# Moving the first two query blocks onto the paired attention path and block 0 onto the seven-product projection, with staging moves split per chunk and prologue loads reordered

A Trainium2 kernel in Tile, reviewed for correctness before it was run.

## The reference

~~~python
import numpy as np
import jax
import jax.numpy as jnp
def _softmax(x, axis=-1):
    return jax.nn.softmax(x, axis=axis)
def _gelu(x):
    return jax.nn.gelu(x, approximate=True)
def _silu(x):
    return jax.nn.silu(x)
def _sigmoid(x):
    return jax.nn.sigmoid(x)
def _layernorm(x, axis=-1, eps=1e-05):
    m = jnp.mean(x, axis=axis, keepdims=True)
    v = jnp.var(x, axis=axis, keepdims=True)
    return (x - m) / jnp.sqrt(v + eps)
def _scatter_add(tgt, idx, src, axis=0):
    return tgt.at[idx].add(src)
def _segment_sum(src, seg, n):
    return jax.ops.segment_sum(src, seg, n)
kernel_name = 'mk_pixart_seq_d1_seqx_r2_67aa4b'
def setup_inputs(seed: int=0):
    np.random.seed(seed)
    _w = jnp.asarray
    def _rec_inputs():
        import jax
        import jax.numpy as jnp
        _rk = jax.random.key(seed)
        x = -0.0003929 + 0.9999 * jax.random.normal(jax.random.fold_in(_rk, 1), (16, 1024, 512), jnp.float32)
        _lenS = 1024 - jax.random.randint(jax.random.fold_in(_rk, 7), (16,), 0, max(1, 1024 // 4) + 1, jnp.int32)
        _lenS2 = 64 - jax.random.randint(jax.random.fold_in(_rk, 8), (16,), 0, max(1, 64 // 4) + 1, jnp.int32)
        _ctx_1024P = jax.random.normal(jax.random.fold_in(_rk, 11), (16, 16, 512), jnp.float32)
        _ctx_1024c = jax.random.dirichlet(jax.random.fold_in(_rk, 511), 0.3 * jnp.ones((16,), jnp.float32), (16, 64))
        _ctx_1024t = jnp.einsum('bsk,bkd->bsd', _ctx_1024c, _ctx_1024P)
        _ctx_1024t = _ctx_1024t * jax.lax.rsqrt(jnp.mean(jnp.square(_ctx_1024t)) + 1e-12) * 0.953939
        ctx_1024 = -1.39393e-06 + 0.999914 * (_ctx_1024t + 0.3 * jax.random.normal(jax.random.fold_in(_rk, 611), (16, 64, 512), jnp.float32))
        cond_1024 = -0.00920427 + 1.00102 * jax.random.normal(jax.random.fold_in(_rk, 12), (16, 512), jnp.float32)
        return (x, ctx_1024, cond_1024)
    x, ctx_1024, cond_1024 = _rec_inputs()
    def _L0_xcond_setup():
        import jax, jax.numpy as jnp
        import numpy as np
        EPS = 1e-05
        def _ada_ln(x, c, W_ss, b_ss):
            mu = jnp.mean(x, axis=-1, keepdims=True)
            var = jnp.mean((x - mu) ** 2, axis=-1, keepdims=True)
            h = (x - mu) / jnp.sqrt(var + EPS)
            ss = jax.nn.silu(c) @ W_ss + b_ss
            scale, bias = jnp.split(ss, 2, axis=-1)
            return (1.0 + scale)[:, None, :] * h + bias[:, None, :]
        key = jax.random.key(seed)
        ks = jax.random.split(key, 12)
        B, Lq, Lkv, H = (8, 1024, 256, 512)
        s = 0.02
        return {'x_q': jax.random.normal(ks[0], (B, Lq, H), jnp.float32), 'x_kv': jax.random.normal(ks[1], (B, Lkv, H), jnp.float32), 't_vec': jax.random.normal(ks[2], (B, H), jnp.float32), 'Wq': jax.random.normal(ks[3], (H, H), jnp.float32) * s, 'bq': jnp.zeros((H,), jnp.float32), 'Wkv': jax.random.normal(ks[4], (H, 2 * H), jnp.float32) * s, 'bkv': jnp.zeros((2 * H,), jnp.float32), 'Wp': jax.random.normal(ks[5], (H, H), jnp.float32) * s, 'bp': jnp.zeros((H,), jnp.float32), 'Wss_q': jax.random.normal(ks[6], (H, 2 * H), jnp.float32) * s, 'bss_q': jnp.zeros((2 * H,), jnp.float32), 'Wss_kv': jax.random.normal(ks[7], (H, 2 * H), jnp.float32) * s, 'bss_kv': jnp.zeros((2 * H,), jnp.float32)}
    _L0_xcond_all = _L0_xcond_setup()
    _L0_xcond_in = {k: v for k, v in _L0_xcond_all.items() if k in ('Wq', 'bq', 'Wkv', 'bkv', 'Wp', 'bp', 'Wss_q', 'bss_q', 'Wss_kv', 'bss_kv')}
    del _L0_xcond_all
    return {'x': x, 'ctx_1024': ctx_1024, 'cond_1024': cond_1024, 'L0_xcond_Wq': _L0_xcond_in['Wq'], 'L0_xcond_bq': _L0_xcond_in['bq'], 'L0_xcond_Wkv': _L0_xcond_in['Wkv'], 'L0_xcond_bkv': _L0_xcond_in['bkv'], 'L0_xcond_Wp': _L0_xcond_in['Wp'], 'L0_xcond_bp': _L0_xcond_in['bp'], 'L0_xcond_Wss_q': _L0_xcond_in['Wss_q'], 'L0_xcond_bss_q': _L0_xcond_in['bss_q'], 'L0_xcond_Wss_kv': _L0_xcond_in['Wss_kv'], 'L0_xcond_bss_kv': _L0_xcond_in['bss_kv']}
def reference(x, ctx_1024, cond_1024, L0_xcond_Wq, L0_xcond_bq, L0_xcond_Wkv, L0_xcond_bkv, L0_xcond_Wp, L0_xcond_bp, L0_xcond_Wss_q, L0_xcond_bss_q, L0_xcond_Wss_kv, L0_xcond_bss_kv):
    import jax
    import jax.numpy as jnp
    def _L0_xcond_ref(x_q, x_kv, t_vec, Wq, bq, Wkv, bkv, Wp, bp, Wss_q, bss_q, Wss_kv, bss_kv):
        import jax, jax.numpy as jnp
        import numpy as np
        EPS = 1e-05
        def _ada_ln(x, c, W_ss, b_ss):
            mu = jnp.mean(x, axis=-1, keepdims=True)
            var = jnp.mean((x - mu) ** 2, axis=-1, keepdims=True)
            h = (x - mu) / jnp.sqrt(var + EPS)
            ss = jax.nn.silu(c) @ W_ss + b_ss
            scale, bias = jnp.split(ss, 2, axis=-1)
            return (1.0 + scale)[:, None, :] * h + bias[:, None, :]
        B, Lq, H = x_q.shape
        Lkv = x_kv.shape[1]
        nh = 16
        dh = H // nh
        xq = _ada_ln(x_q, t_vec, Wss_q, bss_q)
        xkv = _ada_ln(x_kv, t_vec, Wss_kv, bss_kv)
        q = (xq @ Wq + bq).reshape(B, Lq, nh, dh)
        kv = (xkv @ Wkv + bkv).reshape(B, Lkv, 2, nh, dh)
        k = kv[:, :, 0]
        v = kv[:, :, 1]
        scores = jnp.einsum('bqhd,bkhd->bhqk', q, k) / jnp.sqrt(jnp.float32(dh))
        attn = jax.nn.softmax(scores, axis=-1)
        out = jnp.einsum('bhqk,bkhd->bqhd', attn, v).reshape(B, Lq, H)
        return x_q + (out @ Wp + bp)
    x = _L0_xcond_ref(x, ctx_1024, cond_1024, L0_xcond_Wq, L0_xcond_bq, L0_xcond_Wkv, L0_xcond_bkv, L0_xcond_Wp, L0_xcond_bp, L0_xcond_Wss_q, L0_xcond_bss_q, L0_xcond_Wss_kv, L0_xcond_bss_kv)
    return x
_drawn_inputs = setup_inputs
def setup_inputs(seed=0):
    import zlib
    import numpy as np
    out = dict(_drawn_inputs(seed))
    spreads = {'L0_xcond_bq': (0.0, 2.0),
     'L0_xcond_bkv': (0.0, 0.1),
     'L0_xcond_bp': (0.0, 0.1),
     'L0_xcond_bss_q': (0.0, 0.8),
     'L0_xcond_bss_kv': (0.0, 0.341)}
    factors = {'L0_xcond_Wq': 6.191, 'L0_xcond_Wss_q': 8.0}
    for name, (base, spread) in spreads.items():
        noise = np.random.default_rng([zlib.crc32(name.encode()), seed]).standard_normal(out[name].shape)
        drawn = base * np.exp(spread * noise) if base else spread * noise
        out[name] = jnp.asarray(drawn.astype(out[name].dtype))
    for name, factor in factors.items():
        out[name] = (out[name] * factor).astype(out[name].dtype)
    return out
~~~

## The kernel before

This version passed the check below.

Parts that the change does not touch are left out, as marked.

~~~python
import math
from contextlib import ExitStack
import concourse.bass as bass
import concourse.tile as tile
from concourse import mybir
from concourse._compat import with_exitstack
from concourse.masks import make_identity
F32 = mybir.dt.float32
AF = mybir.ActivationFunctionType
ALU = mybir.AluOpType
AX = mybir.AxisListType
PSUM = bass.MemoryType.PSUM
P = 128
EPS = 1e-5
@with_exitstack
def cross_attention_block(
    ctx: ExitStack,
    tc: tile.TileContext,
    x: bass.AP,
    context: bass.AP,
    cond: bass.AP,
    w_q: bass.AP,
# ... lines 23 to 32 left out
):
    nc = tc.nc
    B, LQ, H = x.shape
    LKV = context.shape[1]
    NH = 16
    DH = H // NH
    NC = H // P
    HPC = P // DH
    TB = 512
    NT = TB // P
    BPB = LQ // TB
    NB = B * BPB
    NJ = TB // 32
    HK = LKV // 2
    SCALE = 1.0 / math.sqrt(DH)
    assert H == 512 and 2 * LKV == P and BPB == 2 and NC == 4 and HPC == 4 and B == 16
    const = ctx.enter_context(tc.tile_pool(name="const", bufs=1))
    xpool = ctx.enter_context(tc.tile_pool(name="xpool", bufs=2))
    hpool = ctx.enter_context(tc.tile_pool(name="hpool", bufs=1))
    qpool = ctx.enter_context(tc.tile_pool(name="qpool", bufs=2))
    big = ctx.enter_context(tc.tile_pool(name="big", bufs=1))
    rpool = ctx.enter_context(tc.tile_pool(name="rpool", bufs=1))
    opool = ctx.enter_context(tc.tile_pool(name="opool", bufs=1))
    kvpool = ctx.enter_context(tc.tile_pool(name="kvpool", bufs=1))
    wpool = ctx.enter_context(tc.tile_pool(name="wpool", bufs=1))
    dram = ctx.enter_context(tc.tile_pool(name="dram", bufs=2, space=bass.MemoryType.DRAM))
    small = ctx.enter_context(tc.tile_pool(name="small", bufs=3))
    ps_s = ctx.enter_context(tc.tile_pool(name="ps_s", bufs=2, space=PSUM))
    ps_m = ctx.enter_context(tc.tile_pool(name="ps_m", bufs=1, space=PSUM))
# ... lines 62 to 64 left out
    def bank(name, k=None):
# ... lines 66 to 68 left out
        return ps_m.tile([P, TB], F32, tag=f"mm{k}", name=name)
    early = opool.tile([P, NC, TB], F32, tag="ot", name="early").rearrange("p c n -> p (c n)")
    room = [0]
    def early_tile(p, n):
        room[0] += n
        return early[:p, room[0] - n : room[0]]
    c_sb = early_tile(B, H)
    nc.sync.dma_start(c_sb, cond)
    x_tiles, r_tiles = {}, {}
    def rows_of(a, i):
        b, s = divmod(i, BPB)
        return a[b, s * TB : (s + 1) * TB, :].rearrange("(t p) h -> p t h", p=P)
    GROUPS = {"A": 0, "B": 1}
    PER = B // len(GROUPS)
    def load_x(i):
        t = xpool.tile([P, NT, H], F32, tag="x", name=f"x_{i}")
        if i in GROUPS:
            b = GROUPS[i] * PER
            rows = context[b : b + PER].rearrange("b k h -> (b k) h")
            src = rows.rearrange("(t p) h -> p t h", p=P)
        else:
# ... lines 90 to 96 left out
    def load_residual(i):
        tag = "r" if i < NB - 1 else "x"
        r = xpool.tile([P, NT, H], F32, tag=tag, name=f"r_{i}")
        nc.sync.dma_start(r, rows_of(x, i))
        r_tiles[i] = r
    w_ss = {}
    SS_HOMES = {
        ("kv", 0): (big, "big0"),
        ("kv", 1): (big, "big1"),
        ("q", 0): (rpool, "spread"),
        ("q", 1): (qpool, "wq"),
    }
    def load_scale_shift(name, w, j):
        pool, tag = SS_HOMES[name, j]
        t = pool.tile([P, NC, H], F32, tag=tag, name=f"wss_{name}_{j}")
        for h in range(2):
# ... lines 113 to 118 left out
    NBR = 6 * NC
# ... lines 120 to 125 left out
    w_k_sb = big.tile([P, NC, H], F32, tag="big3", name="w_k_sb")
    wv_sums = xpool.tile([P, 4, NC // 2, H // 2], F32, tag="r", name="wv_sums")
    w_v_sb = xpool.tile([P, NC, H], F32, tag="r", name="w_v_sb")
    def load_context_weights(j, m):
        t = (w_k_sb, w_v_sb)[j]
        half = H // 2
# ... lines 132 to 136 left out
    w_q_sb = const.tile([P, NC, H], F32, name="w_q_sb")
    def load_query_weights():
        nc.sync.dma_start(w_q_sb, w_q.rearrange("(c p) o -> p c o", p=P))
    b_v_sb = opool.tile([P, H], F32, tag="s1", name="b_v_sb")
    def load_value_bias():
        b = b_kv[H : 2 * H].rearrange("(o h) -> o h", o=1)
        nc.sync.dma_start(b_v_sb, b.to_broadcast([P, H]))
    b_p_sb = const.tile([P, H], F32, name="b_p_sb")
    w_p_sb = const.tile([P, NC, H], F32, name="w_p_sb")
    def load_projection_bias():
        nc.sync.dma_start(b_p_sb, b_p.rearrange("(o h) -> o h", o=1).to_broadcast([P, H]))
    def load_projection():
        nc.sync.dma_start(w_p_sb, w_p.rearrange("(c p) o -> p c o", p=P))
    load_x("A")
    load_scale_shift("kv", w_ss_kv, 0)
    load_context_weights(0, 0)
    load_scale_shift("kv", w_ss_kv, 1)
    load_context_weights(1, 0)
    load_context_weights(0, 1)
    load_context_weights(1, 1)
    load_value_bias()
    load_x(0)
    load_scale_shift("q", w_ss_q, 0)
    load_scale_shift("q", w_ss_q, 1)
    ident = const.tile([P, P], F32, name="ident")
    make_identity(nc, ident)
    load_biases()
    eps_sb = const.tile([P, 1], F32, name="eps_sb")
    nc.vector.memset(eps_sb, EPS)
    ln_half = const.tile([P, 1], F32, name="ln_half")
    nc.vector.memset(ln_half, -math.log(2.0))
    BW = 32
    WARM = 36
    silu_t = early_tile(P, NC * BW).rearrange("p (c b) -> p c b", c=NC)
    nc.vector.memset(silu_t, 0.0)
    pc = bank("pc", 0)
    for c in range(NC):
        nc.tensor.transpose(
            pc[:, c * B : (c + 1) * B], c_sb[:, c * P : (c + 1) * P], ident[:B, :B]
        )
# ... lines 177 to 182 left out
    bias_t = const.tile([P, NBR], F32, name="bias_t")
    bq_t = bias_t[:, 4 * NC : 5 * NC]
    bk_t = bias_t[:, 5 * NC : 6 * NC]
    def biases():
        pb = bank("pb", 1)
        nc.tensor.transpose(pb[:, :NBR], brow, ident[:NBR, :NBR])
        nc.vector.tensor_copy(bias_t, pb[:, :NBR])
        ones = bias_t[:, : 4 * NC].rearrange("p (n h c) -> p n h c", n=2, h=2)[:, :, 0, :]
# ... lines 191 to 193 left out
    def spare(name, half):
        if half == 0:
            spares[name] = ps_s.tile([P, 2, TB], F32, tag="s", name=name)
        return spares[name][:, half, :]
    def scale_shift_rows(name, h):
        if h == 0:
            pss_tiles[name] = [bank(f"ps{k}_kv", 2 + k) if name == "kv" else spare("ss_q", k) for k in range(2)]
        pss = pss_tiles[name][0]
        for c in range(NC):
            for p in range(NC):
                nc.tensor.matmul(
                    pss[32 * p : 32 * p + 32, h * P : (h + 1) * P],
                    lhsT=silu_t[:, c, :],
                    rhs=w_ss[name, h][:, c, p * P : (p + 1) * P],
                    start=(c == 0),
                    stop=(c == NC - 1),
                    skip_group_check=True,
                )
    ssr = {}
# ... lines 213 to 215 left out
    def scale_shift(name, off, h, n=1):
        rows = ssr.pop((name, h))
        pst = pss_tiles[name][1]
        if h == 0:
            ss[name] = const.tile([P, 2 * NC, BW], F32, name=f"ss_{name}")
        for k in range(n):
            j = h + k
            nc.tensor.transpose(
                pst[:, j * P : (j + 1) * P], rows[:, k * P : (k + 1) * P], ident
            )
# ... lines 226 to 234 left out
    def row_stats(mv, r):
        bs = small.tile([P, 6], F32, tag="bs", name="bs")
        nc.vector.bn_stats(bs, r)
        nc.vector.bn_aggr(mv, bs)
    def rstd_of(mv, n, apart):
        rstd = small.tile([P, 2, n], F32, tag="rstdq", name="rstdq")
        work = small.tile([P, 4, n], F32, tag="workq", name="workq")
# ... lines 242 to 261 left out
    def q_stats(i, ts=range(NT)):
        if ts[0] == 0:
            q_mv[i] = small.tile([P, NT, 2], F32, tag="mvq", name=f"mvq_{i}")
# ... lines 265 to 287 left out
    def turn(i, ts):
        if ts[0] == 0:
            ht_tiles[i] = hpool.tile([P, 4, NC, NT, 32], F32, tag="ht", name=f"ht_{i}")
# ... lines 291 to 297 left out
    def features_tile(i):
        if i in GROUPS:
            pool, tag = (big, "big0") if i == "A" else (qpool, "vb")
            t = pool.tile([P, NC, TB], F32, tag=tag, name=f"xk_{i}", bufs=1)
        else:
            t = qpool.tile([P, 4, NC, NT * 32], F32, tag="xt", name=f"xt_{i}")
        xt_tiles[i] = t
        return t
    def move(i, two=False, ks=range(4)):
        if ks[0] == 0:
            features_tile(i)
# ... lines 309 to 317 left out
    def turned_features(i, t):
        if t == 0:
            features_tile(i)
        if t < 2:
            spares[i, t] = ps_s.tile([P, 2, TB], F32, tag="s", name=f"pxk_{i}_{t}")
# ... lines 323 to 354 left out
    def turned_scaled(c):
# ... lines 356 to 361 left out
        )
    def scale_features(i, cs=range(NC)):
        xt, b = xt_tiles[i], i // BPB
        for c in cs:
# ... lines 366 to 372 left out
    HO, HT, HC = H // 2, TB // 2, NC // 2
# ... lines 374 to 390 left out
    def feature_sums(i, eng=nc.gpsimd, steps=range(4)):
        if i in GROUPS:
            if i not in xsums:
                pool, tag = (big, "big1") if i == "A" else (opool, "ot")
                xsums[i] = pool.tile([P, 4, HC, HT], F32, tag=tag, name=f"xk_sums_{i}")
        else:
            if "q" not in xsums:
                xsums["q"] = qpool.tile([P, 4, 2, HC, P], F32, tag="wq", name="xt_sums")
# ... lines 399 to 409 left out
    CONTEXT_BANKS = {
# ... lines 411 to 427 left out
    def seven(i, name, n, banks):
# ... lines 429 to 434 left out
        for m in range(2):
            for c in range(HC):
# ... lines 437 to 441 left out
                else:
                    lhsT, rhs = a[:, c, m * P : (m + 1) * P], x[:, :, c, :]
                    out_ = out_.rearrange("p (g n) -> p g n", g=2)
                nc.tensor.matmul(
                    out_,
                    lhsT=lhsT,
                    rhs=rhs,
                    start=new and m == 0 and c == 0,
                    stop=c == HC - 1,
                    skip_group_check=True,
                )
    def seed(i, name, banks):
        qa[name, 1] = bank(f"p{name}_{i}_2", banks[1])
        nc.scalar.copy(qa[name, 1], qa[name, 0])
    OUTS = {1: (0, 0, 0), 2: (1, 0, 0), 6: (0, 1, 0), 7: (1, 1, 1), 3: (0, 0, 1)}
    ADDS = {2: (1, 0, 0), 5: (0, 1, 1), 4: (1, 1, 0)}
# ... lines 458 to 461 left out
    def places(dst, name, h, k, o):
        pq = qa[name, k][:, o % 2 * HT : (o % 2 + 1) * HT]
        dst = dst[:, o, :].rearrange("p (t g b) -> p g t b", t=NT, g=4)
        return (
            pq.rearrange("p (g t b) -> p g t b", g=2, t=NT),
            dst[:, 2 * h : 2 * h + 2],
        )
    def query_out(i, n):
        k, m, h = OUTS[n]
        if n == 2:
            qt_tiles[i] = qpool.tile([P, NC, TB], F32, tag="qt", name=f"qt_{i}", bufs=1)
# ... lines 473 to 480 left out
    K_all = {g: kvpool.tile([P, NC, TB], F32, tag=f"K{g}", name=f"K_{g}") for g in GROUPS}
    V_all = {g: kvpool.tile([P, PER, 2, P], F32, tag=f"V{g}", name=f"V_{g}") for g in GROUPS}
    for g, at in GROUPS.items():
        for bl in range(PER):
            k_tiles[at * PER + bl] = K_all[g][:, :, bl * LKV : (bl + 1) * LKV]
            v_tiles[at * PER + bl] = V_all[g][:, bl]
    def key_out(i, n):
        k, m, h = OUTS[n]
# ... lines 489 to 498 left out
    def value_places(i, m, h, k):
        if i not in stages:
            stages[i] = wpool.tile([P, NT, H], F32, tag="WT", name=f"stage_{i}")
        dst = stages[i][:, 2 * h : 2 * h + 2, m * HO : (m + 1) * HO]
        return qa["v", k].rearrange("p (t f) -> p t f", t=2), dst
    def value_out(i, n):
        k, m, h = OUTS[n]
        src, dst = value_places(i, m, h, k)
        b = b_v_sb[:, m * HO : (m + 1) * HO]
        nc.vector.tensor_tensor(dst, src, b.unsqueeze(1).to_broadcast([P, 2, HO]), ALU.add)
    def value_added(i, n):
        k, m, h = ADDS[n]
        src, dst = value_places(i, m, h, k)
        nc.vector.tensor_tensor(dst, src, dst, ALU.add)
    def value_move(i, m):
        alone = 0 if i == "A" else PER - 1
        for c in (2 * m, 2 * m + 1):
            cols = slice(c * P, (c + 1) * P)
            for j in range(2):
                ts = list(range(NT))
                if alone % 2 == j:
                    ts.remove(alone // 2)
                nc.sync.dma_start(
                    V_all[i][64 * m : 64 * m + 64, 2 * ts[0] + j : 2 * ts[-1] + j + 1 : 2, c % 2, :],
                    stages[i][j * LKV : (j + 1) * LKV, ts[0] : ts[-1] + 1, cols],
                )
            for z in range(2):
                at = alone % 2 * LKV + z * HK
                nc.sync.dma_start(
                    V_all[i][32 * c : 32 * c + 32, alone, z, :],
                    stages[i][at : at + HK, alone // 2, cols],
                )
    def context_product(i, name, n):
        seven(i, name, n, CONTEXT_BANKS[i, name])
    def context_out(i, name, n):
        if i != "A" and n == 1:
            seed(i, name, CONTEXT_BANKS[i, name])
        elif n in OUTS and (i, n) != ("A", 2):
            (key_out if name == "k" else value_out)(i, n)
        else:
            (key_added if name == "k" else value_added)(i, n)
    def paired(i):
        return 2 <= i < NB - 2
    s_tiles, m_tiles = {}, {}
    s_banks = {}
    def score_products(i, z):
        kt, qt = k_tiles[i // BPB], qt_tiles[i]
        pss = [ps_s.tile([P, 2, TB], F32, tag="s", name=f"ps_{i}_{z}_{e}") for e in range(2)]
        for c in range(NC):
            for r in range(HPC):
                rows = slice(32 * r, 32 * r + 32)
                nc.tensor.matmul(
                    pss[r // 2][32 * c : 32 * c + 32, r % 2, :],
                    lhsT=kt[rows, c, z * HK : (z + 1) * HK],
                    rhs=qt[rows, c, :],
                    start=True,
                    stop=True,
                )
        if z == 0:
            m_tiles[i] = small.tile([P, 2, HPC, NJ], F32, tag="m2", name=f"m2_{i}")
        if i < NB - 1:
            pool, tag = big, f"big{i % 2 * 2 + z if z == 0 or i == 1 else 1}"
        else:
            pool, tag = ((hpool, "ht"), (qpool, "xt"))[z]
        s_tiles[i, z] = pool.tile([P, HPC, TB], F32, tag=tag, name=f"s_{i}_{z}")
        s_banks[i, z] = pss
    def maximum(i, z, e):
        nc.vector.tensor_reduce(
# ... lines 567 to 569 left out
            ALU.max,
            apply_transpose=True,
        )
    def copied(i, z, e):
        nc.scalar.copy(s_tiles[i, z][:, 2 * e : 2 * e + 2, :], s_banks[i, z][e])
    def scores(i, z, crossed=False):
        score_products(i, z)
        maximum(i, z, 0)
# ... lines 578 to 582 left out
    def spread(i, src, name, other=False):
        if other:
            t = qpool.tile([P, 4, NC, NT * 32], F32, tag="xt", name=name)
            t = t.rearrange("p g c n -> p (g c n)")
        else:
            t = rpool.tile([P, HPC * TB], F32, tag="spread", name=name)
        nc.vector.transpose(t, src.unsqueeze(2).to_broadcast([P, HPC * NJ, 32]))
        return t.rearrange("p (r q) -> p r q", r=HPC)
    mb_tiles = {}
    def maxima(i):
        m = small.tile([P, HPC * NJ], F32, tag="m", name=f"m_{i}")
        both(m, m_tiles.pop(i), ALU.max)
        mb_tiles[i] = spread(i, m, f"mb_{i}", other=i == NB - 1)
    def subtract(i, eng=nc.gpsimd, zs=(0, 1)):
        for z in zs:
# ... lines 598 to 600 left out
    def weights(i, z):
        s = p = s_tiles[i, z]
        if z == 1 and paired(i):
            raw_tiles[i] = s
            p = s_tiles[i, z] = big.tile([P, HPC, TB], F32, tag="big3", name=f"p_{i}")
        nc.scalar.activation(p, s, AF.Exp, scale=SCALE)
    def swapped(i):
        for g in range(2):
            at = 64 * g
            nc.sync.dma_start(s_tiles[i, 1][at : at + 32], s_tiles[i, 0][at + 32 : at + 64])
    def again(i, g):
        at = 64 * g
        nc.scalar.activation(
# ... lines 614 to 617 left out
    def sums(i, z):
        if z == 0:
            l_tiles[i] = small.tile([P, 2, HPC, NJ], F32, tag="l2", name=f"l2_{i}", bufs=1)
        nc.vector.tensor_reduce(
# ... lines 622 to 624 left out
            ALU.add,
            apply_transpose=True,
        )
    vb_tiles = {}
    def inverse(i):
        v = small.tile([P, HPC * NJ], F32, tag="v", name=f"v_{i}")
        both(v, l_tiles.pop(i), ALU.add)
        nc.vector.reciprocal(v, v)
        vb_tiles[i] = spread(i, v, f"vb_{i}", other=i == NB - 1)
    def divide(i, eng=nc.gpsimd):
        vb = vb_tiles.pop(i)
        for z in range(2):
            eng.tensor_tensor(s_tiles[i, z], s_tiles[i, z], vb, ALU.mult)
    sum_tiles, lt_tiles, vt_rows = {}, {}, {}
    def total(i):
        if paired(i):
            t = qpool.tile([P, HPC, TB], F32, tag="vb", name=f"sum_{i}", bufs=1)
        else:
            pool, tag = (xpool, "x") if i == NB - 2 else (big, f"big{(i + 1) % 2 * 2}")
            t = pool.tile([P, HPC, TB], F32, tag=tag, name=f"sum_{i}")
        nc.gpsimd.tensor_tensor(t, s_tiles[i, 0], s_tiles[i, 1], ALU.add)
        sum_tiles[i] = t
    def row_total(i):
        lt_tiles[i] = small.tile([P, HPC, NJ], F32, tag="lt", name=f"lt_{i}")
        nc.vector.tensor_reduce(
# ... lines 650 to 652 left out
            ALU.add,
            apply_transpose=True,
        )
    def halves_total(i):
        lt_tiles[i] = small.tile([P, HPC, NJ], F32, tag="lt", name=f"lt_{i}")
        both(lt_tiles[i].rearrange("p r j -> p (r j)"), l_tiles.pop(i), ALU.add)
    def inverse_rows(i):
        lt = lt_tiles.pop(i)
        nc.vector.reciprocal(lt, lt)
        v = small.tile([P, NC, NJ], F32, tag="vr", name=f"vr_{i}")
        d = dram.tile([NC, 32, HPC, NJ], F32, tag="lt", name=f"ltd_{i}")
# ... lines 664 to 667 left out
    def spread_rows(i):
        v = vt_rows.pop(i).rearrange("p c j -> p (c j)")
        t = qpool.tile([P, NC, TB], F32, tag="vb", name=f"vb_{i}", bufs=1)
# ... lines 671 to 674 left out
    def divided(i):
        vb = vb_tiles.pop(i)
        pool, tag = (big, "big2") if i == NB - 2 else (opool, "ot")
        ot = pool.tile([P, NC, TB], F32, tag=tag, name=f"ot_{i}")
        ot_tiles[i] = ot
        po = po_tiles.pop(i)
        for e in range(len(po)):
            if len(po) == NC:
                nc.vector.tensor_tensor(ot[:, e, :], po[e], vb[:, e, :], ALU.mult)
                if e < 2:
                    biased(i + 1, 2 + e)
            else:
                cs = slice(2 * e, 2 * e + 2)
                nc.vector.tensor_tensor(ot[:, cs, :], po[e], vb[:, cs, :], ALU.mult)
    po_tiles, ot_tiles = {}, {}
    def mix(i, apart=True, ks=(None,) * NC):
        vt = v_tiles[i // BPB]
        if apart:
            pairs = [ps_s.tile([P, 2, TB], F32, tag="s", name=f"po_{i}_{e}") for e in range(2)]
            po = [pairs[c // 2][:, c % 2, :] for c in range(NC)]
            po_tiles[i] = pairs
        else:
            po = [bank(f"po_{i}_{c}", ks[c]) for c in range(NC)]
            po_tiles[i] = po
        for z in range(2):
            p = s_tiles.pop((i, z))
            if paired(i):
                for r in range(HPC):
                    for g in range(2):
                        rows = slice(64 * g, 64 * g + 64)
                        nc.tensor.matmul(
                            po[2 * g + z][32 * r : 32 * r + 32, :],
                            lhsT=vt[rows, z, 32 * r : 32 * r + 32],
                            rhs=p[rows, r, :],
                            start=True,
                            stop=True,
                        )
                continue
            for r in range(HPC):
                for c in range(NC):
                    rows = slice(32 * c, 32 * c + 32)
                    nc.tensor.matmul(
                        po[c][32 * r : 32 * r + 32, :],
                        lhsT=vt[rows, z, 32 * r : 32 * r + 32],
# ... lines 719 to 722 left out
    def mixed(i, es=(0, 1)):
        if es[0] == 0:
            if i == NB - 2:
                ot = hpool.tile([P, 4, NC, NT, 32], F32, tag="ht", name=f"ot_{i}")
                ot_tiles[i] = ot.rearrange("p k c t b -> p k (c t b)")
            else:
                ot_tiles[i] = opool.tile([P, NC, TB], F32, tag="ot", name=f"ot_{i}")
        n = NC // len(po_tiles[i])
        for e in es:
            for c in range(2 * e, 2 * e + 2, n):
                dst = ot_tiles[i][:, c : c + n, :] if n > 1 else ot_tiles[i][:, c, :]
                nc.scalar.copy(dst, po_tiles[i][c // n])
    pp_tiles = {}
    def project(i, t, later=False):
        pp = bank(f"pp_{i}_{t}")
        for c in range(NC):
            nc.tensor.matmul(
                pp,
                lhsT=ot_tiles[i][:, c, t * P : (t + 1) * P],
                rhs=w_p_sb[:, c, :],
                start=(c == 0),
                stop=(c == NC - 1),
            )
        pp_tiles[i, t] = pp
        if not later:
            projected(i, t)
    def project_seed(i, t):
        pp_tiles[i, t] = bank(f"pp_{i}_{t}", 2 + t % 2)
        nc.scalar.copy(pp_tiles[i, t], b_p_sb)
    def project_seeded(i, t):
        pp = pp_tiles[i, t]
        for c in range(NC):
            nc.tensor.matmul(
                pp,
                lhsT=ot_tiles[i][:, c, t * P : (t + 1) * P],
                rhs=w_p_sb[:, c, :],
                start=False,
                stop=(c == NC - 1),
                skip_group_check=True,
            )
    def projected(i, t):
        r = r_tiles[i]
        nc.vector.tensor_add(r[:, t, :], pp_tiles.pop((i, t)), r[:, t, :])
        nc.sync.dma_start(rows_of(out, i)[:, t, :], r[:, t, :])
        if t == NT - 1:
            r_tiles.pop(i)
    wt = {}
    def half_weights(k, o):
        return w_p_sb[:, k * HC : (k + 1) * HC, o * HO : (o + 1) * HO]
    def weight_sums():
        tt = nc.gpsimd.tensor_tensor
        WT = wt[0] = wpool.tile([P, 4, HC, HO], F32, tag="WT", name="WT")
# ... lines 775 to 777 left out
        tt(WT[:, 3], half_weights(1, 0), WT[:, 1], ALU.subtract)
    b_first, b_second = b_p_sb[:, :HO], b_p_sb[:, HO:]
    b_diff = const.tile([P, HO], F32, name="b_diff")
    acc = {}
    def acc_bank(i, n):
        if n == 2 and i >= NB - 2:
            return 1 if i == NB - 2 else 3
        return (2 if n in (1, 6, 5, 3) else 3) - (2 if i == NB - 1 else 0)
    def biased(i, k):
        b = b_first if k == 2 else b_diff
        k = acc_bank(i, 1 if k == 2 else 7)
        acc[k] = bank(f"pp_{i}_{k}", k)
        b = b.unsqueeze(1).to_broadcast([P, 2, HO])
        nc.scalar.copy(acc[k].rearrange("p (t h) -> p t h", t=2), b)
    s1_tiles, s2_tiles = {}, {}
    def half_rows(i, m, k):
        return ot_tiles[i][:, k * HC : (k + 1) * HC, m * HT : (m + 1) * HT]
    def row_sums(i, n):
        tt = nc.gpsimd.tensor_tensor
        if n == 0:
            s1_tiles[i] = opool.tile([P, HC, HT], F32, tag="s1", name=f"s1_{i}")
            tt(s1_tiles[i], half_rows(i, 1, 0), half_rows(i, 0, 0), ALU.subtract)
            tt(half_rows(i, 1, 0), half_rows(i, 1, 1), half_rows(i, 1, 0), ALU.subtract)
        else:
            s2_tiles[i] = opool.tile([P, HC, HT], F32, tag="s2", name=f"s2_{i}")
            tt(s2_tiles[i], half_rows(i, 1, 1), s1_tiles[i], ALU.subtract)
            tt(half_rows(i, 0, 1), half_rows(i, 0, 1), s2_tiles[i], ALU.subtract)
    def product(i, n):
        rows, cols = {
            1: (lambda: half_rows(i, 0, 0), lambda: half_weights(0, 0)),
# ... lines 808 to 816 left out
        if n == 2:
            acc[k] = bank(f"pp_{i}_{n}", k)
        for t in range(2):
            for c in range(HC):
                nc.tensor.matmul(
                    acc[k][:, t * HO : (t + 1) * HO],
                    lhsT=rows[:, c, t * P : (t + 1) * P],
                    rhs=cols[:, c, :],
                    start=n == 2 and t == 0 and c == 0,
                    stop=c == HC - 1,
                    skip_group_check=True,
                )
    def added(i, n):
        m, o = {1: (0, 0), 2: (0, 0), 6: (0, 1), 7: (1, 1), 5: (1, 1), 4: (0, 1), 3: (1, 0)}[n]
        r = r_tiles[i][:, 2 * m : 2 * m + 2, o * HO : (o + 1) * HO]
        k = acc_bank(i, n)
        a = acc[k].rearrange("p (t h) -> p t h", t=2)
        if i == NB - 1:
            for ts in ((0,), (1,)) if n == 3 else ((0, 1),):
                ts = slice(ts[0], ts[-1] + 1)
                nc.vector.tensor_add(r[:, ts, :], a[:, ts, :], r[:, ts, :])
                if n in (2, 3, 4, 5):
                    dst = rows_of(out, i)[:, 2 * m : 2 * m + 2, o * HO : (o + 1) * HO]
                    nc.sync.dma_start(dst[:, ts, :], r[:, ts, :])
            return
        nc.vector.tensor_add(r, a, r)
        if n in (3, 4):
            nc.sync.dma_start(
                rows_of(out, i)[:, 2 * m : 2 * m + 2, :], r_tiles[i][:, 2 * m : 2 * m + 2, :]
            )
    w_k_sums = big.tile([P, 4, HC, HO], F32, tag="big2", name="w_k_sums")
    w_q_sums = qpool.tile([P, 4, HC, HO], F32, tag="wq", name="w_q_sums")
    warm = bank("warm", 1)
    for _ in range(WARM):
        nc.tensor.transpose(warm[:, :P], ident, ident)
    q_stats("A", (0,))
    q_stats("A", (1,))
# ... lines 854 to 857 left out
    hidden("A", (1,))
    scale_shift_rows("kv", 0)
    biases()
    hidden("A", (0,))
    column_sums("k", w_k_sb, w_k_sums, (2,))
    turned_features("A", 0)
    scale_shift_taken("kv", 0)
    hidden("A", (2,))
    column_sums("k", w_k_sb, w_k_sums, (0,))
    turned_features("A", 1)
    turned_features("A", 2)
    scale_shift("kv", 2 * NC, 0)
    column_sums("v", w_v_sb, wv_sums, (2,))
    column_sums("v", w_v_sb, wv_sums, (0,))
    turned_features("A", 3)
    modulated("A", 0, 0, nc.scalar)
    load_x("B")
    column_sums("k", w_k_sb, w_k_sums, (1,))
    column_sums("v", w_v_sb, wv_sums, (1,))
    modulated("A", 0, 0, nc.vector)
    scale_shift_rows("kv", 1)
    modulated("A", 0, 1, nc.scalar)
    context_product("A", "k", 1)
    column_sums("v", w_v_sb, wv_sums, (3,))
    scale_shift_taken("kv", 1)
    column_sums("k", w_k_sb, w_k_sums, (3,))
    modulated("A", 0, 1, nc.vector)
    scale_shift("kv", 2 * NC, 1)
    modulated("A", 1, 0, nc.vector)
    modulated("A", 1, 0, nc.scalar)
# ... lines 888 to 925 left out
    hidden(0, (3,))
    load_x(1)
    q_stats("B", (2,))
    scale_shift_taken("q", 0, 2)
# ... lines 930 to 966 left out
    q_stats(1, (2,))
    load_x(2)
    modulated("B", 0, 1, nc.scalar)
    q_stats(1, (3,))
# ... lines 971 to 998 left out
    query_out(0, 6)
    load_x(3)
    context_out("B", "k", 2)
    q_stats(2, (0,))
    query_out(0, 7)
    q_stats(2, (1,))
    move(1, two=True)
    q_stats(2, (2,))
    context_product("B", "k", 6)
    context_out("B", "k", 6)
    query_product(0, 5)
    query_product(0, 4)
    value_move("A", 0)
    q_stats(2, (3,))
    query_added(0, 5)
    q_stats(3, (0,))
    q_stats(3, (1,))
    q_scale(2)
    query_product(0, 3)
    value_move("A", 1)
    context_product("B", "k", 7)
    context_product("B", "k", 5)
    q_stats(3, (2,))
    query_added(0, 4)
    hidden(2, (0,))
    hidden(2, (1,))
# ... lines 1025 to 1029 left out
    turn(2, (0,))
    load_x(4)
    turn(2, (1,))
    turn(2, (2,))
# ... lines 1034 to 1057 left out
    hidden(3, (3,))
    query_product(1, 2)
    context_out("B", "k", 3)
    context_product("B", "v", 1)
    query_out(1, 2)
    query_product(1, 6)
    move(2)
    copied(0, 1, 0)
    query_product(1, 7)
    context_out("B", "v", 1)
    maxima(0)
    copied(0, 1, 1)
    feature_sums(1, nc.gpsimd, (3,))
# ... lines 1071 to 1082 left out
    hidden(3, (1,))
    weights(0, 0)
    turn(3, (0,))
    weights(0, 1)
    scale_features(2, (1,))
    total(0)
    hidden(3, (2,))
    q_stats(4, (2,))
    query_product(1, 5)
    scale_features(2, (3,))
    query_product(1, 4)
    turn(3, (1,))
    scale_features(2, (2,))
# ... lines 1096 to 1104 left out
    context_product("B", "v", 4)
    load_x(5)
    turn(3, (3,))
    query_out(1, 3)
    feature_sums(2, nc.gpsimd, (0,))
    row_total(0)
    inverse_rows(0)
    move(3)
    score_products(1, 0)
    maximum(1, 0, 0)
    copied(1, 0, 1)
    copied(1, 0, 0)
    context_out("B", "v", 4)
    maximum(1, 0, 1)
    query_product(2, 1)
    score_products(1, 1)
    maximum(1, 1, 0)
    maximum(1, 1, 1)
    load_residual(1)
    q_scale(4)
    context_product("B", "v", 3)
    load_residual(0)
    query_seed(2)
    maxima(1)
    feature_sums(2, nc.gpsimd, (1,))
    context_out("B", "v", 3)
    feature_sums(2, nc.gpsimd, (2,))
    copied(1, 1, 0)
    copied(1, 1, 1)
    project_seed(0, 1)
    query_product(2, 2)
    query_out(2, 2)
    hidden(4, (0,))
    mix(0)
    subtract(1, zs=(0,))
    spread_rows(0)
    query_product(2, 6)
    hidden(4, (2,))
    project_seed(0, 0)
    query_out(2, 6)
    hidden(4, (1,))
    value_move("B", 1)
    divided(0)
    q_stats(5, (0,))
    subtract(1, zs=(1,))
    weights(1, 0)
    hidden(4, (3,))
    q_stats(5, (1,))
    scale_features(3, (2,))
    turn(4, (0,))
# ... lines 1155 to 1157 left out
    query_product(2, 5)
    scale_features(3, (0,))
    turn(4, (1,))
    q_stats(5, (2,))
    q_stats(5, (3,))
    query_out(2, 7)
    project_seeded(0, 1)
    project_seeded(0, 0)
    turn(4, (2,))
    total(1)
    query_added(2, 5)
    projected(0, 0)
    query_product(2, 4)
    query_added(2, 4)
    value_move("B", 0)
    project_seed(0, 2)
    row_total(1)
    projected(0, 1)
    scale_features(3, (1,))
    query_product(2, 3)
    scale_features(3, (3,))
    q_scale(5)
    feature_sums(3, nc.gpsimd, (0,))
    load_x(6)
    feature_sums(3, nc.gpsimd, (1,))
    query_out(2, 3)
    feature_sums(3, nc.gpsimd, (2,))
    project_seeded(0, 2)
    inverse_rows(1)
    score_products(2, 0)
    feature_sums(3, nc.gpsimd, (3,))
    copied(2, 0, 0)
    turn(4, (3,))
    maximum(2, 0, 1)
    maximum(2, 0, 0)
    query_product(3, 1)
    project_seed(0, 3)
    copied(2, 0, 1)
    weight_sums()
    query_seed(3)
    score_products(2, 1)
    query_product(3, 2)
    move(4)
    projected(0, 2)
    maximum(2, 1, 0)
    project_seeded(0, 3)
    maximum(2, 1, 1)
    maxima(2)
    subtract(2, zs=(0,))
    hidden(5, (0,))
    hidden(5, (1,))
    query_product(3, 6)
    mix(1)
    copied(2, 1, 1)
    copied(2, 1, 0)
    spread_rows(1)
    query_out(3, 2)
    biased(1, 2)
    subtract(2, zs=(1,))
    q_stats(6, (0,))
    q_stats(6, (1,))
    projected(0, 3)
    divided(1)
    query_product(3, 7)
    query_out(3, 6)
    weights(2, 0)
    query_out(3, 7)
    product(1, 1)
    hidden(5, (2,))
    hidden(5, (3,))
    row_sums(1, 0)
    turn(5, (0,))
    weights(2, 1)
    scale_features(4, (1,))
    turn(5, (1,))
    added(1, 1)
    turn(5, (2,))
    query_product(3, 5)
    scale_features(4, (0,))
    load_x(7)
    query_added(3, 5)
    scale_features(4, (3,))
    product(1, 2)
    added(1, 2)
    total(2)
    query_product(3, 4)
    turn(5, (3,))
    biased(1, 3)
    scale_features(4, (2,))
    row_sums(1, 1)
    q_stats(6, (2,))
    q_stats(6, (3,))
# ... lines 1250 to 1252 left out
    query_product(3, 3)
    swapped(2)
    load_residual(2)
    q_scale(6)
    row_total(2)
    feature_sums(4, nc.gpsimd, (2,))
    product(1, 7)
    feature_sums(4, nc.gpsimd, (3,))
    inverse_rows(2)
    move(5)
    query_out(3, 3)
    for i in range(3, NB - 2):
        a, b, n, f = i - 1, i - 2, i + 1, i + 2
        scores(i, 0, crossed=True)
        again(a, 0)
        product(b, 6)
        added(b, 6)
        query_product(n, 1)
        query_seed(n)
        again(a, 1)
        added(b, 7)
        scores(i, 1)
        product(b, 5)
        added(b, 5)
        maxima(i)
        subtract(i)
        product(b, 4)
        if i < NB - 3:
            hidden(i + 3, (0, 1, 2))
        query_product(n, 2)
        query_out(n, 2)
        product(b, 3)
        spread_rows(a)
        if i < NB - 3:
            hidden(i + 3, (3,))
        added(b, 4)
        added(b, 3)
        biased(a, 2)
        load_residual(i)
        mix(a)
        divided(a)
        row_sums(a, 0)
        query_product(n, 6)
        weights(i, 0)
        query_out(n, 6)
        product(a, 1)
        if i + 4 < NB:
            q_stats(i + 4, (0,))
        added(a, 1)
        query_product(n, 7)
        query_out(n, 7)
        if i + 4 < NB:
            q_stats(i + 4, (1,))
        weights(i, 1)
        total(i)
        product(a, 2)
        if i < NB - 3:
            turn(i + 3, range(NT))
        added(a, 2)
        biased(a, 3)
        scale_features(f)
        row_sums(a, 1)
        if i == NB - 3:
            load_residual(NB - 1)
        swapped(i)
        query_product(n, 5)
        query_added(n, 5)
        if i + 4 < NB:
            q_stats(i + 4, (2,))
        query_product(n, 4)
        query_added(n, 4)
        if i + 4 < NB:
            q_stats(i + 4, (3,))
        query_product(n, 3)
        query_out(n, 3)
        feature_sums(f)
        product(a, 7)
        row_total(i)
        inverse_rows(i)
        if i + 3 < NB:
            move(i + 3, ks=(0,))
            if i < NB - 5:
                load_x(i + 5)
            move(i + 3, ks=(1, 2, 3))
        if i + 4 < NB:
            q_scale(i + 4)
    y, z = NB - 2, NB - 1
    residual(y - 1)
    scores(y, 0, crossed=True)
# ... lines 1342 to 1435 left out
_INS = [
# ... lines 1437 to 1450 left out
_OUTS = [((16, 1024, 512), "float32")]
def kernel(**inputs):
# ... lines 1453 to 1459 left out
    for name in _INS:
        a = _np.ascontiguousarray(inputs[name])
        arrays[f"in_{name}_dram"] = a
        args.append(nc.dram_tensor(f"in_{name}_dram", a.shape, _mybir.dt.from_np(a.dtype), kind="ExternalInput").ap())
    for i, (shape, dtype) in enumerate(_OUTS):
        dt = _mybir.dt.from_np(_np.dtype(dtype))
        args.append(nc.dram_tensor(f"out_{i}_dram", shape, dt, kind="ExternalOutput").ap())
# ... lines 1467 to 1471 left out
~~~

## The change

Query blocks 0 and 1 join the steady-state scheme. Their softmax weights are rearranged by `swapped` and `again`, so that `mix` contracts over all 64 keys, and block 0 is projected with the seven-product method instead of four seeded full products. Only the last batch keeps the separate value layout. `value_move` and `move` are issued one chunk at a time, and loads, residuals and value moves are placed so that transfers overlap compute better.

~~~diff
--- before.py
+++ after.py
@@ -146,19 +146,8 @@
     def load_projection_bias():
         nc.sync.dma_start(b_p_sb, b_p.rearrange("(o h) -> o h", o=1).to_broadcast([P, H]))
     def load_projection():
         nc.sync.dma_start(w_p_sb, w_p.rearrange("(c p) o -> p c o", p=P))
-    load_x("A")
-    load_scale_shift("kv", w_ss_kv, 0)
-    load_context_weights(0, 0)
-    load_scale_shift("kv", w_ss_kv, 1)
-    load_context_weights(1, 0)
-    load_context_weights(0, 1)
-    load_context_weights(1, 1)
-    load_value_bias()
-    load_x(0)
-    load_scale_shift("q", w_ss_q, 0)
-    load_scale_shift("q", w_ss_q, 1)
     ident = const.tile([P, P], F32, name="ident")
     make_identity(nc, ident)
     load_biases()
     eps_sb = const.tile([P, 1], F32, name="eps_sb")
@@ -509,21 +498,22 @@
     def value_added(i, n):
         k, m, h = ADDS[n]
         src, dst = value_places(i, m, h, k)
         nc.vector.tensor_tensor(dst, src, dst, ALU.add)
-    def value_move(i, m):
-        alone = 0 if i == "A" else PER - 1
-        for c in (2 * m, 2 * m + 1):
+    def value_move(i, cs):
+        alone = PER - 1 if i == "B" else None
+        for c in cs:
+            m = c // 2
             cols = slice(c * P, (c + 1) * P)
             for j in range(2):
                 ts = list(range(NT))
-                if alone % 2 == j:
+                if alone is not None and alone % 2 == j:
                     ts.remove(alone // 2)
                 nc.sync.dma_start(
                     V_all[i][64 * m : 64 * m + 64, 2 * ts[0] + j : 2 * ts[-1] + j + 1 : 2, c % 2, :],
                     stages[i][j * LKV : (j + 1) * LKV, ts[0] : ts[-1] + 1, cols],
                 )
-            for z in range(2):
+            for z in range(2 if alone is not None else 0):
                 at = alone % 2 * LKV + z * HK
                 nc.sync.dma_start(
                     V_all[i][32 * c : 32 * c + 32, alone, z, :],
                     stages[i][at : at + HK, alone // 2, cols],
@@ -537,9 +527,9 @@
             (key_out if name == "k" else value_out)(i, n)
         else:
             (key_added if name == "k" else value_added)(i, n)
     def paired(i):
-        return 2 <= i < NB - 2
+        return i < NB - 2
     s_tiles, m_tiles = {}, {}
     s_banks = {}
     def score_products(i, z):
         kt, qt = k_tiles[i // BPB], qt_tiles[i]
@@ -556,9 +546,9 @@
                 )
         if z == 0:
             m_tiles[i] = small.tile([P, 2, HPC, NJ], F32, tag="m2", name=f"m2_{i}")
         if i < NB - 1:
-            pool, tag = big, f"big{i % 2 * 2 + z if z == 0 or i == 1 else 1}"
+            pool, tag = big, f"big{i % 2 * 2 if z == 0 else 1}"
         else:
             pool, tag = ((hpool, "ht"), (qpool, "xt"))[z]
         s_tiles[i, z] = pool.tile([P, HPC, TB], F32, tag=tag, name=f"s_{i}_{z}")
         s_banks[i, z] = pss
@@ -636,12 +626,12 @@
         for z in range(2):
             eng.tensor_tensor(s_tiles[i, z], s_tiles[i, z], vb, ALU.mult)
     sum_tiles, lt_tiles, vt_rows = {}, {}, {}
     def total(i):
-        if paired(i):
+        if 0 < i < NB - 2:
             t = qpool.tile([P, HPC, TB], F32, tag="vb", name=f"sum_{i}", bufs=1)
         else:
-            pool, tag = (xpool, "x") if i == NB - 2 else (big, f"big{(i + 1) % 2 * 2}")
+            pool, tag = (xpool, "x") if i else (big, "big2")
             t = pool.tile([P, HPC, TB], F32, tag=tag, name=f"sum_{i}")
         nc.gpsimd.tensor_tensor(t, s_tiles[i, 0], s_tiles[i, 1], ALU.add)
         sum_tiles[i] = t
     def row_total(i):
@@ -745,22 +735,8 @@
             )
         pp_tiles[i, t] = pp
         if not later:
             projected(i, t)
-    def project_seed(i, t):
-        pp_tiles[i, t] = bank(f"pp_{i}_{t}", 2 + t % 2)
-        nc.scalar.copy(pp_tiles[i, t], b_p_sb)
-    def project_seeded(i, t):
-        pp = pp_tiles[i, t]
-        for c in range(NC):
-            nc.tensor.matmul(
-                pp,
-                lhsT=ot_tiles[i][:, c, t * P : (t + 1) * P],
-                rhs=w_p_sb[:, c, :],
-                start=False,
-                stop=(c == NC - 1),
-                skip_group_check=True,
-            )
     def projected(i, t):
         r = r_tiles[i]
         nc.vector.tensor_add(r[:, t, :], pp_tiles.pop((i, t)), r[:, t, :])
         nc.sync.dma_start(rows_of(out, i)[:, t, :], r[:, t, :])
@@ -843,8 +819,19 @@
         if n in (3, 4):
             nc.sync.dma_start(
                 rows_of(out, i)[:, 2 * m : 2 * m + 2, :], r_tiles[i][:, 2 * m : 2 * m + 2, :]
             )
+    load_x("A")
+    load_scale_shift("kv", w_ss_kv, 0)
+    load_context_weights(0, 0)
+    load_scale_shift("kv", w_ss_kv, 1)
+    load_context_weights(1, 0)
+    load_context_weights(0, 1)
+    load_context_weights(1, 1)
+    load_value_bias()
+    load_x(0)
+    load_scale_shift("q", w_ss_q, 0)
+    load_scale_shift("q", w_ss_q, 1)
     w_k_sums = big.tile([P, 4, HC, HO], F32, tag="big2", name="w_k_sums")
     w_q_sums = qpool.tile([P, 4, HC, HO], F32, tag="wq", name="w_q_sums")
     warm = bank("warm", 1)
     for _ in range(WARM):
@@ -1001,22 +988,27 @@
     context_out("B", "k", 2)
     q_stats(2, (0,))
     query_out(0, 7)
     q_stats(2, (1,))
-    move(1, two=True)
+    move(1, two=True, ks=(0,))
+    move(1, two=True, ks=(1,))
+    move(1, two=True, ks=(2,))
+    move(1, two=True, ks=(3,))
     q_stats(2, (2,))
     context_product("B", "k", 6)
     context_out("B", "k", 6)
     query_product(0, 5)
     query_product(0, 4)
-    value_move("A", 0)
+    value_move("A", (0,))
+    value_move("A", (1,))
     q_stats(2, (3,))
     query_added(0, 5)
     q_stats(3, (0,))
     q_stats(3, (1,))
     q_scale(2)
     query_product(0, 3)
-    value_move("A", 1)
+    value_move("A", (2,))
+    value_move("A", (3,))
     context_product("B", "k", 7)
     context_product("B", "k", 5)
     q_stats(3, (2,))
     query_added(0, 4)
@@ -1060,9 +1052,12 @@
     context_out("B", "k", 3)
     context_product("B", "v", 1)
     query_out(1, 2)
     query_product(1, 6)
-    move(2)
+    move(2, ks=(0,))
+    move(2, ks=(1,))
+    move(2, ks=(2,))
+    move(2, ks=(3,))
     copied(0, 1, 0)
     query_product(1, 7)
     context_out("B", "v", 1)
     maxima(0)
@@ -1085,8 +1080,9 @@
     turn(3, (0,))
     weights(0, 1)
     scale_features(2, (1,))
     total(0)
+    swapped(0)
     hidden(3, (2,))
     q_stats(4, (2,))
     query_product(1, 5)
     scale_features(2, (3,))
@@ -1108,9 +1104,12 @@
     query_out(1, 3)
     feature_sums(2, nc.gpsimd, (0,))
     row_total(0)
     inverse_rows(0)
-    move(3)
+    move(3, ks=(0,))
+    move(3, ks=(1,))
+    move(3, ks=(2,))
+    move(3, ks=(3,))
     score_products(1, 0)
     maximum(1, 0, 0)
     copied(1, 0, 1)
     copied(1, 0, 0)
@@ -1119,33 +1118,38 @@
     query_product(2, 1)
     score_products(1, 1)
     maximum(1, 1, 0)
     maximum(1, 1, 1)
+    load_residual(0)
+    value_move("B", (0,))
+    value_move("B", (1,))
+    value_move("B", (2,))
+    value_move("B", (3,))
     load_residual(1)
     q_scale(4)
     context_product("B", "v", 3)
-    load_residual(0)
     query_seed(2)
     maxima(1)
     feature_sums(2, nc.gpsimd, (1,))
     context_out("B", "v", 3)
     feature_sums(2, nc.gpsimd, (2,))
     copied(1, 1, 0)
     copied(1, 1, 1)
-    project_seed(0, 1)
     query_product(2, 2)
     query_out(2, 2)
     hidden(4, (0,))
+    again(0, 0)
+    again(0, 1)
+    biased(0, 2)
     mix(0)
     subtract(1, zs=(0,))
     spread_rows(0)
     query_product(2, 6)
     hidden(4, (2,))
-    project_seed(0, 0)
     query_out(2, 6)
     hidden(4, (1,))
-    value_move("B", 1)
     divided(0)
+    row_sums(0, 0)
     q_stats(5, (0,))
     subtract(1, zs=(1,))
     weights(1, 0)
     hidden(4, (3,))
@@ -1160,20 +1164,22 @@
     turn(4, (1,))
     q_stats(5, (2,))
     q_stats(5, (3,))
     query_out(2, 7)
-    project_seeded(0, 1)
-    project_seeded(0, 0)
+    product(0, 1)
+    added(0, 1)
+    product(0, 2)
+    added(0, 2)
+    biased(0, 3)
+    row_sums(0, 1)
     turn(4, (2,))
     total(1)
+    weight_sums()
+    swapped(1)
     query_added(2, 5)
-    projected(0, 0)
     query_product(2, 4)
     query_added(2, 4)
-    value_move("B", 0)
-    project_seed(0, 2)
     row_total(1)
-    projected(0, 1)
     scale_features(3, (1,))
     query_product(2, 3)
     scale_features(3, (3,))
     q_scale(5)
@@ -1181,33 +1187,43 @@
     load_x(6)
     feature_sums(3, nc.gpsimd, (1,))
     query_out(2, 3)
     feature_sums(3, nc.gpsimd, (2,))
-    project_seeded(0, 2)
     inverse_rows(1)
+    product(0, 7)
     score_products(2, 0)
+    product(0, 6)
+    added(0, 6)
+    added(0, 7)
     feature_sums(3, nc.gpsimd, (3,))
     copied(2, 0, 0)
     turn(4, (3,))
     maximum(2, 0, 1)
     maximum(2, 0, 0)
     query_product(3, 1)
-    project_seed(0, 3)
     copied(2, 0, 1)
-    weight_sums()
     query_seed(3)
     score_products(2, 1)
+    product(0, 5)
+    added(0, 5)
     query_product(3, 2)
-    move(4)
-    projected(0, 2)
+    product(0, 4)
+    product(0, 3)
+    added(0, 4)
+    added(0, 3)
+    move(4, ks=(0,))
+    move(4, ks=(1,))
+    move(4, ks=(2,))
+    move(4, ks=(3,))
     maximum(2, 1, 0)
-    project_seeded(0, 3)
     maximum(2, 1, 1)
     maxima(2)
     subtract(2, zs=(0,))
     hidden(5, (0,))
     hidden(5, (1,))
     query_product(3, 6)
+    again(1, 0)
+    again(1, 1)
     mix(1)
     copied(2, 1, 1)
     copied(2, 1, 0)
     spread_rows(1)
@@ -1215,9 +1231,8 @@
     biased(1, 2)
     subtract(2, zs=(1,))
     q_stats(6, (0,))
     q_stats(6, (1,))
-    projected(0, 3)
     divided(1)
     query_product(3, 7)
     query_out(3, 6)
     weights(2, 0)
@@ -1258,9 +1273,12 @@
     feature_sums(4, nc.gpsimd, (2,))
     product(1, 7)
     feature_sums(4, nc.gpsimd, (3,))
     inverse_rows(2)
-    move(5)
+    move(5, ks=(0,))
+    move(5, ks=(1,))
+    move(5, ks=(2,))
+    move(5, ks=(3,))
     query_out(3, 3)
     for i in range(3, NB - 2):
         a, b, n, f = i - 1, i - 2, i + 1, i + 2
         scores(i, 0, crossed=True)
~~~

## The check

The check is the build for the chip, then a run in the instruction-level simulator with its race detector on. The run must end, and the outputs must be finite and agree with the reference within bounds. The ways it can end:

A. it passes
B. a data race: two accesses to the same memory (SBUF, PSUM or DRAM) that nothing orders, a PSUM bank conflict among them
C. a semaphore race: a wait that different increments can meet, or an increment or clear that is not ordered with a wait and can change what the wait sees
D. deadlock or hang: instructions wait on each other for ever, whether the build finds the cycle, the simulator stops, or the run times out
E. NaN or inf turns up in an output or on the way
F. wrong values: finite, but they differ from the reference by more than the check allows
G. a read of memory that was never written or still holds another tile's data, or an access out of bounds
H. the build refuses the kernel: no space, an operand or instruction that the hardware rules do not allow, or a check of the builder such as low-precision accumulation
I. the chip stops the program with an error

## The review, before the run

**Value staging (least trust).** `stages["B"]` is `[P, NT, H]`, tag `WT` in `wpool`, `bufs=1`, so it takes over the slot of `stage_A`. For B its regions are filled as follows:
- n=2 fills m=0, h=0.
- n=6 and n=4 fill m=1, h=0.
- n=7 and n=5 fill m=1, h=1.
- n=3 alone fills m=0, h=1.

From `OUTS[3] = (0, 0, 1)`, `value_places` gives `stages["B"][:, 2:4, 0:256]`. No entry of `ADDS` names that quarter.

The new text calls `value_move("B", (0,))` to `(3,)` straight after `maximum(1, 1, 1)` and `load_residual(0)`. `context_product("B", "v", 3)` and `context_out("B", "v", 3)` come after those calls. Before the change both B moves followed that `context_out`.

With c=0 and `alone`=7, the j=0 DMA reads `stages[0:64, 0:4, 0:128]` and the j=1 DMA reads `stages[64:128, 0:3, 0:128]`. The separate moves read t=3 in partitions 64 to 127. Chunk 1 does the same in columns 128:256. All of these include t=2 or t=3 of the quarter that n=3 has not written.

Dependencies follow program order, so nothing makes these DMAs wait for the later `value_out`. It is only ordered behind them as a write after a read. The slot's bytes there are still `stage_A`'s, and the simulator refuses such a read. If it were allowed, batches 12 to 15 would use group A's values in chunks 0 and 1. Chunks 2 and 3 (m=1) are complete once `context_out("B", "v", 4)` has run.

**Value layout.** Paired `mix` reads `vt[64g:64g+64, z, ...]` for chunk 2g+z. `value_move` writes `64*m`, `c % 2` with `m = c // 2`, which matches. A has no lone batch and B keeps 7, in agreement with `paired(i)` being `i < NB - 2`. The A moves keep their places.

**Slot `big1`.** `s_0_1` now stays live as `raw_tiles[0]` until `again(0, 1)`. `s_1_1` takes the same tag, and its first writes, `copied(1, 1, 0)` and `copied(1, 1, 1)`, are written before `again(0, ·)`. `again(0, ·)` depends only on `weights(0, ·)`, `total(0)` and `swapped(0)`, so it can be scheduled first. The score banks stay held meanwhile, but `again` needs no PSUM. There is no cycle. `s_2_1` comes after `again(1, ·)`.

**Slots `big3` and `vb`.**
- `big3` goes `w_k_sb`, `p_0`, `p_1`, `p_2`. `mix(0)` precedes `p_1`'s place, and `mix(1)` precedes `weights(2, 1)`.
- `vb` goes `xk_B`, `vb_0`, `sum_1`, `vb_1`, `sum_2`. Each reader precedes the next writer. `sum_0` stays in `big2` because `xk_B` is still live.

**Residual slots.** Tag `r` has two slots, last held by `wv_sums` and `w_v_sb`. `load_residual(1)` may now wait for `context_product("B", "v", 3)`, but that product does not need `r_1`, so this is delay rather than deadlock.

**Seven-product projection of block 0.** `biased(0, 2)` uses bank 2. Product 2 opens bank 3, `added(0, 2)` reads it, and `biased(0, 3)` then seeds it. The sequence 7, 6, 5, 4, 3 with its `added` calls finishes before `biased(1, 2)`. `row_sums(0, 1)` follows product 2, which needs the unmodified rows. The lazy column lambdas let products 1 and 2 precede `weight_sums()`, assuming those two use raw weights. By the PSUM page of the Trainium skill, ScalarE writes do not change the accumulate bits. The earlier full-bank matmuls leave them set, as the old `project_seed` already required.

**Softmax rearrangement.** `total(0)` precedes `swapped(0)`, and `again` precedes `mix(0)`. For block 1, `total(1)`, `swapped(1)`, `again(1, ·)`, `mix(1)` is the same order.

**Prologue.** The moved loads have no reader between the old and new places. Splitting `move` by `ks` keeps the k=0 allocation first.

Chances: A 3%, B 2%, C 0.5%, D 3%, E 3%, F 5%, G 82%, H 1%, I 0.5%.
Forecast: G.

## The result

The version deadlocked.

~~~text
DeadlockException: Deadlock detected!
Tile s_1_1_1078 (needed by I-1125, InstTensorCopy from kernel.py::564) is waiting for a slot of tag 'big1' of pool 'big' (bufs=1); all of that tag's slots are held by s_0_1_860.
If the tiles on a line above must be live at the same time, raise bufs= for their tag or give some of them another tag.
  line 1485, in kernel: with _tile.TileContext(nc) as tc:
~~~

## The repair

A later version passed the same check. Against the failing version:

~~~diff
--- before.py
+++ after.py
@@ -1110,41 +1110,41 @@
     move(3, ks=(2,))
     move(3, ks=(3,))
     score_products(1, 0)
     maximum(1, 0, 0)
     copied(1, 0, 1)
     copied(1, 0, 0)
     context_out("B", "v", 4)
     maximum(1, 0, 1)
     query_product(2, 1)
+    again(0, 0)
+    again(0, 1)
     score_products(1, 1)
     maximum(1, 1, 0)
     maximum(1, 1, 1)
     load_residual(0)
-    value_move("B", (0,))
-    value_move("B", (1,))
     value_move("B", (2,))
     value_move("B", (3,))
     load_residual(1)
     q_scale(4)
     context_product("B", "v", 3)
     query_seed(2)
     maxima(1)
     feature_sums(2, nc.gpsimd, (1,))
     context_out("B", "v", 3)
+    value_move("B", (0,))
+    value_move("B", (1,))
     feature_sums(2, nc.gpsimd, (2,))
     copied(1, 1, 0)
     copied(1, 1, 1)
     query_product(2, 2)
     query_out(2, 2)
     hidden(4, (0,))
-    again(0, 0)
-    again(0, 1)
     biased(0, 2)
     mix(0)
     subtract(1, zs=(0,))
     spread_rows(0)
     query_product(2, 6)
     hidden(4, (2,))
     query_out(2, 6)
     hidden(4, (1,))
     divided(0)
@@ -1196,18 +1196,20 @@
     added(0, 7)
     feature_sums(3, nc.gpsimd, (3,))
     copied(2, 0, 0)
     turn(4, (3,))
     maximum(2, 0, 1)
     maximum(2, 0, 0)
     query_product(3, 1)
     copied(2, 0, 1)
     query_seed(3)
+    again(1, 0)
+    again(1, 1)
     score_products(2, 1)
     product(0, 5)
     added(0, 5)
     query_product(3, 2)
     product(0, 4)
     product(0, 3)
     added(0, 4)
     added(0, 3)
     move(4, ks=(0,))
@@ -1215,20 +1217,18 @@
     move(4, ks=(2,))
     move(4, ks=(3,))
     maximum(2, 1, 0)
     maximum(2, 1, 1)
     maxima(2)
     subtract(2, zs=(0,))
     hidden(5, (0,))
     hidden(5, (1,))
     query_product(3, 6)
-    again(1, 0)
-    again(1, 1)
     mix(1)
     copied(2, 1, 1)
     copied(2, 1, 0)
     spread_rows(1)
     query_out(3, 2)
     biased(1, 2)
     subtract(2, zs=(1,))
     q_stats(6, (0,))
     q_stats(6, (1,))
~~~

## Which parts matter

Each of these was run through the same check:

- only the part of the repair at lines 1140 to 1141 (from `again(0, 0)`) of the failing version: read memory that it had not written, or went out of bounds ("RuntimeError: Attempt to read data for sbuf tensor stage_B_930 (id: 100) accessed memory that's potentially conflicting with /   - stage_A_345 (line 490, id: 41)")
- the repair without its part at lines 1119 to 1119 (from `score_products(1, 1)`) of the failing version: gave wrong values ("output 0 (16, 1024, 512): relative error 2.030e-02 (under 2e-2 is asked for); farthest at (0, 444, 412): 1.0995292663574219 for 0.29498401284217834")
- the repair without its part at lines 1123 to 1124 (from `value_move("B", (0,))`) of the failing version: read memory that it had not written, or went out of bounds ("RuntimeError: Attempt to read data for sbuf tensor stage_B_930 (id: 100) accessed memory that's potentially conflicting with /   - stage_A_345 (line 490, id: 41)")
- the repair without its part at lines 1134 to 1134 (from `feature_sums(2, nc.gpsimd, (2,))`) of the failing version: read memory that it had not written, or went out of bounds ("RuntimeError: Attempt to read data for sbuf tensor V_B_132 (id: 21) accessed memory that's uninitialized")
- the repair without its part at lines 1205 to 1205 (from `score_products(2, 1)`) of the failing version: gave wrong values ("output 0 (16, 1024, 512): relative error 2.049e-02 (under 2e-2 is asked for); farthest at (0, 830, 468): 2.053380012512207 for 2.722329616546631")
- only the part of the repair at lines 1123 to 1124 (from `value_move("B", (0,))`) of the failing version: deadlocked, as before

## Why

**The fault.** Three edits combine: two to the tiles, and the place given to the new `again(0, ·)` calls.

- `paired` now returns `i < NB - 2`, so block 0 is paired. `weights(0, 1)` then keeps the score tile as `raw_tiles[i] = s` and writes the exponentials to `big3`. The raw tile `s_0_1` stays in `big1` until `again(0, 0)` and `again(0, 1)` have read it. The operand lines of `again` are left out above, but the runs of parts bear this out.
- The tag of `s_1_1` changed. The old expression `i % 2 * 2 + z if z == 0 or i == 1 else 1` gave `big3` for i=1, z=1. The new one, `i % 2 * 2 if z == 0 else 1`, gives `big1`. `big` has `bufs=1`, so `s_1_1` must take over the slot of `s_0_1`.
- The first writes of `s_1_1` are `copied(1, 1, 0)` and `copied(1, 1, 1)`. Both stand in the code before `again(0, 0)` and `again(0, 1)`.

In code order the waiter, a `copied` copy writing `s_1_1`, comes first. The holder's last readers, the two `again(0, ·)`, come after it. Line 564 of the message is the `nc.scalar.copy` in `copied`. `again` is `nc.scalar.activation`, so both run on ScalarE. The copy waits for a slot that only later work on its own engine can free.

A wait on later-written work is not fatal in itself. `mix(1)` needs both `ps_s` slots, which the `score_products(2, 1)` tiles hold until `copied(2, 1, ·)`, written after `mix(1)`. That order stands in the passing version before the change and in the repaired one. There the waiter is on the PE and the reader on ScalarE.

The steady loop already places `again(a, 0)` and `again(a, 1)` before `scores(i, 1)`. The hand-written opening for block 0 did not follow it.

**What removes it.** The repair puts `again(0, 0)` and `again(0, 1)` before `score_products(1, 1)`. They still follow `total(0)` and `swapped(0)`, and the last readers of `s_0_1` now precede the first writes of `s_1_1`. This is a cure: nothing is dropped. Deleting the late calls alone (lines 1140 to 1141) ended the deadlock, which ties it to those calls. Removing them without the early insertion gave wrong values (2.030e-02), so the calls themselves are needed.

**A second fault behind it.** With the deadlock out of the way, the simulator refused a read of `stage_B` bytes still belonging to `stage_A`. `value_move("B", (0,))` and `(1,)` stand before `context_out("B", "v", 3)`, the only writer of the quarter m=0, h=1. The repair removes them at 1123 and inserts them after that `context_out`. Keeping the early calls brought the refusal back. Leaving out the later insertion left `V_B` uninitialised. Removing the early calls alone still deadlocked, so this part has nothing to do with the reported failure.

**The `again(1, ·)` move.** In the failing version these calls already precede `copied(2, 1, ·)`, the first writes of `s_2_1`. By code order the move is not needed for this deadlock. The run without the insertion at 1205 only shows that the calls cannot be dropped (2.049e-02). The run of only the part at 1140 to 1141 left them in their old place and did not deadlock, though it lacked block 0's calls. The full repair with them in their old place was not run.

**Not settled.** By its data, `again(0, ·)` could have gone ahead of the copies. Why Tile did not reorder the two is not shown, and left-out lines could add an edge.

## On a chip

The build stops, so nothing reaches a chip. If the instructions were emitted in the written order, the copy would wait on completions that stand behind it in ScalarE's queue, and the chip would hang. That rests on the Trainium skill's "TensorE: Matmul & The Clock Gate", which says ScalarE's queue is strict FIFO; no hardware run is shown.

## The review in hindsight

The review found the right slot and the right pair, then closed the suspicion wrongly. It wrote that `copied(1, 1, 0)` and `copied(1, 1, 1)` "are written before `again(0, ·)`", and went on: "`again(0, ·)` depends only on `weights(0, ·)`, `total(0)` and `swapped(0)`, so it can be scheduled first" and "There is no cycle." That assumed the scheduler would lift a later ScalarE instruction over an earlier one stalled on a slot, and it was not checked.

The code held two signs. `copied` and `again` are both `nc.scalar` calls. The steady loop puts `again(a, 0)` and `again(a, 1)` before `scores(i, 1)`, the call that refills `big1`. The opening breaks that order for block 0.

The forecast G named a real fault. The runs of parts show exactly the `stage_B` against `stage_A` refusal it described, for the two calls it singled out. But a deadlock over slots is found when the kernel is built, so it comes before any read the simulator can refuse. D was given 3%.

## What to carry to other kernels

When a change lengthens a tile's life or moves a tile to another tag with `bufs=1`, write down the last reader of the old tile and the first writer of the new one in code order. If the writer comes first and both run on one engine, do not count on the scheduler to swap them; move the reader up, keeping it behind the work it depends on. When hand-written opening trips join a steady loop's scheme, compare their call order with the loop's. A fault found when the kernel is built hides those that only the simulator finds, so keep looking after the first.
